# A change to a kernel

A Trainium2 kernel in Tile for eight cores. Each change is traced through the code before it is run; then its result is given, and at the end why.

## The inputs

From the reference program:

~~~python
kernel_name = 'mk_perceiver_d1_seqx_r2_e9bed4'
~~~

The reference program's inputs, by name, type and shape, before any split over the cores:

~~~text
x: bfloat16 [4, 128, 512]
ctx_1024: bfloat16 [4, 2048, 512]
L0_xattn_Wq: bfloat16 [512, 1024]
L0_xattn_bq: bfloat16 [1024]
L0_xattn_Wk: bfloat16 [512, 1024]
L0_xattn_bk: bfloat16 [1024]
L0_xattn_Wv: bfloat16 [512, 1024]
L0_xattn_bv: bfloat16 [1024]
L0_xattn_Wo: bfloat16 [1024, 512]
L0_xattn_bo: bfloat16 [512]
L0_attn_head_mask: bfloat16 [16]
L0_attn_qkv_w: bfloat16 [1536, 512]
L0_attn_qkv_b: bfloat16 [1536]
L0_attn_fc_w: bfloat16 [512, 512]
L0_attn_fc_b: bfloat16 [512]
L0_ffn_sim_matrix: bfloat16 [512, 16]
L0_ffn_gates: bfloat16 [16]
L0_ffn_q_proj: bfloat16 [16, 512, 128]
L0_ffn_k_proj: bfloat16 [16, 512, 128]
L0_ffn_v_proj: bfloat16 [16, 512, 128]
L0_ffn_o_proj: bfloat16 [16, 128, 512]
~~~

## The kernel

This version passes the check below.

~~~python
import numpy as np
from concourse import mybir, bass
from concourse.masks import make_identity
from concourse.replica_groups import get_cc_xor_peer_info
from concourse.kernels.custom_comms.operand import DstId, remote_transfer
BF = mybir.dt.bfloat16
F32 = mybir.dt.float32
I32 = mybir.dt.int32
AF = mybir.ActivationFunctionType
ALU = mybir.AluOpType
AX = mybir.AxisListType
ET = mybir.EngineType
GROUPS = [list(range(8))]
def input_shard_spec():
    b = ("core_a", "core_b")
    return {
        "x": (b, None, None),
        "ctx_1024": (b, None, None),
        "L0_xattn_Wq": (None, "hbm"),
        "L0_xattn_bq": ("hbm",),
        "L0_xattn_Wk": (None, "hbm"),
        "L0_xattn_bk": ("hbm",),
        "L0_xattn_Wv": (None, "hbm"),
        "L0_xattn_bv": ("hbm",),
        "L0_xattn_Wo": ("hbm", None),
        "L0_attn_head_mask": ("hbm",),
        "L0_attn_qkv_w": ("hbm", None),
        "L0_attn_qkv_b": ("hbm",),
        "L0_attn_fc_w": (None, "hbm"),
        "L0_ffn_q_proj": (None, None, "hbm"),
        "L0_ffn_k_proj": (None, None, "hbm"),
        "L0_ffn_v_proj": (None, None, "hbm"),
        "L0_ffn_o_proj": (None, None, "hbm"),
    }
def kernel(tc, ins, outs):
    nc = tc.nc
    V, A, PE, G = nc.vector, nc.scalar, nc.tensor, nc.gpsimd
    x, ctx = ins["x"], ins["ctx_1024"]
    i = {k.replace("L0_", ""): v[(slice(None),) * len(v.shape)] for k, v in ins.items()}
    out = outs[0][:, :, :]
    with tc.sbuf_pool(name="c", bufs=1) as cp, nc.allow_non_contiguous_dma(reason="small bias loads"):
        pools = [cp]
        def T(name, shape, dt=BF):
            return pools[-1].tile(shape, dt, name=name)
        s1 = tc.sbuf_pool(name="s1", bufs=1, side=None)
        s1p = s1.__enter__()
        x_sb = T("x_sb", [128, 512])
        wk = s1p.tile([128, 4, 512], BF, name="wk")
        wq = s1p.tile([128, 4, 512], BF, name="wq")
        wv = s1p.tile([128, 4, 512], BF, name="wv")
        wo = T("wo", [128, 4, 512])
        cT = s1p.tile([128, 4, 2048], BF, name="cT")
        r4 = lambda w: w.rearrange("(c p) n -> p c n", p=128)
        wkr = r4(i["xattn_Wk"])
        nc.sync.dma_start_transpose(out=cT[:, :, 0:512], in_=ctx[0, 0:512, :])
        nc.scalar.dma_start(out=wk[:, :, 0:256], in_=wkr[:, :, 0:256])
        nc.scalar.dma_start(out=x_sb[:], in_=x[0])
        nc.scalar.dma_start(out=wk[:, :, 256:512], in_=wkr[:, :, 256:512])
        nc.scalar.dma_start(out=wq[:], in_=r4(i["xattn_Wq"]))
        nc.scalar.dma_start(out=wv[:], in_=r4(i["xattn_Wv"]))
        for g in range(1, 4):
            nc.sync.dma_start_transpose(out=cT[:, :, g * 512:(g + 1) * 512], in_=ctx[0, g * 512:(g + 1) * 512, :])
        eps5, eps12 = T("eps5", [128, 1], F32), T("eps12", [128, 1], F32)
        V.memset(eps5[:], 1e-5)
        V.memset(eps12[:], 1e-12)
        junk = T("junk", [128, 1], F32)
        zeros = T("zeros", [128, 512])
        V.memset(zeros[:], 0.0)
        one1 = T("one1", [1, 128])
        V.memset(one1[:], 1.0)
        half1 = T("half1", [1, 128])
        V.memset(half1[:], 0.5)
        def rowload(name, ap, n):
            t = T(name + "_r", [1, n])
            G.dma_start(out=t[:], in_=ap.unsqueeze(0))
            return t
        bk_r = rowload("bk", i["xattn_bk"], 512)
        bq_r = rowload("bq", i["xattn_bq"], 512)
        ident = T("ident", [128, 128])
        make_identity(nc, ident[:])
        sim_b = T("sim_b", [128, 4, 16])
        G.dma_start(out=sim_b[:], in_=i["ffn_sim_matrix"].rearrange("(p c) e -> p c e", c=4))
        gat_r = rowload("gat", i["ffn_gates"], 16)
        bvB = s1p.tile([128, 512], BF, name="bvB")
        G.dma_start(out=bvB[:], in_=i["xattn_bv"].unsqueeze(0).to_broadcast([128, 512]))
        qkvb_r = rowload("qkvb", i["attn_qkv_b"], 768)
        hm_r = rowload("hm", i["attn_head_mask"], 8)
        bo_r = rowload("bo", i["xattn_bo"], 512)
        fcb_r = rowload("fcb", i["attn_fc_b"], 512)
        identf = T("identf", [128, 128], F32)
        G.tensor_copy(identf[:], ident[:])
        cmask = T("cmask", [128, 128])
        G.memset(cmask[:], 0.0)
        G.affine_select(out=cmask[:], in_=cmask[:], compare_op=ALU.is_ge, fill=-1e30, base=0,
                        pattern=[[-1, 128]], channel_multiplier=1)
        ones = T("ones", [128, 128], F32)
        G.memset(ones[:], 1.0)
        rep = T("rep", [128, 8], F32)
        BIG = 3e38
        G.memset(rep[:], -BIG)
        simf = T("simf", [128, 4, 16], F32)
        G.tensor_copy(simf[:], sim_b[:])
        sq = T("sq", [128, 4, 16], F32)
        G.tensor_tensor(out=sq[:], in0=simf[:], in1=simf[:], op=ALU.mult)
        qkvb_p = T("qkvb_p", [1, 2, 3, 128])
        for a in range(2):
            G.tensor_copy(qkvb_p[:, a].rearrange("o j (r k) -> o j r k", r=4),
                          qkvb_r[:, a * 384:(a + 1) * 384].rearrange("o (r j k) -> o j r k", r=4, j=3))
        hm_p = T("hm_p", [1, 8, 32])
        G.tensor_copy(hm_p[:], hm_r[:].unsqueeze(2).to_broadcast([1, 8, 32]))
        hmf = hm_p[:].rearrange("o h k -> o (h k)")
        wqkvT = T("wqkvT", [128, 4, 768])
        fcT = T("fcT", [128, 2, 512])
        wqk = T("wqk", [128, 2, 4, 256])
        w5 = wqkvT[:].rearrange("p c (h j k) -> p c h j k", h=8, j=3)
        W3 = [T("w3" + nm, [128, 16, 4, 64]) for nm in ("q", "k", "v")]
        wo3 = T("wo3", [128, 16, 256])
        par = nc.sync.partition_id() % 2
        late = []
        late.append(lambda: nc.sync.dma_start_transpose(out=wqkvT[:], in_=i["attn_qkv_w"][:, :]))
        late.append(lambda: (nc.sync.dma_start(out=wo[:], in_=r4(i["xattn_Wo"])),
                             nc.sync.dma_start_transpose(out=fcT[:], in_=i["attn_fc_w"][:, :])))
        def w3load(j, qt):
            nm = "qkv"[j]
            nc.sync.dma_start(out=W3[j][:, qt * 4:qt * 4 + 4],
                              in_=i[f"ffn_{nm}_proj"][qt * 4:qt * 4 + 4].rearrange("e (p c) h -> p e c h", c=4))
        def woload(hh):
            for own in range(2):
                row0 = par * 64 if own == 0 else 64 - par * 64
                nc.sync.dma_start(out=wo3[64 * own:64 * own + 64, 8 * hh:8 * hh + 8, :],
                                  in_=i["ffn_o_proj"][8 * hh:8 * hh + 8, bass.ds(row0, 64), :].rearrange("e h n -> h e n"))
        for qt in range(0, 4, 2):
            for j in range(2):
                late.append(lambda j=j, qt=qt: (w3load(j, qt), w3load(j, qt + 1)))
        late.append(lambda: (w3load(2, 0), w3load(2, 1)))
        late.append(lambda: (w3load(2, 2), w3load(2, 3), woload(0), woload(1)))
        def rsqrt(dst, src, scale, eps, n=2, V=V):
            nm, sh = dst.tensor.name, list(dst.shape)
            v = T("rv_" + nm, sh, F32)
            h = T("rh_" + nm, sh, F32)
            a = T("ra_" + nm, sh, F32)
            V.tensor_scalar(out=v[:], in0=src, scalar1=scale, scalar2=eps, op0=ALU.mult, op1=ALU.add)
            V.tensor_scalar(out=h[:], in0=src, scalar1=-0.5 * scale, scalar2=-0.5 * eps, op0=ALU.mult, op1=ALU.add)
            V.tensor_scalar(out=dst.bitcast(I32), in0=v[:].bitcast(I32), scalar1=-0.5, scalar2=float(0x5F3759DF),
                            op0=ALU.mult, op1=ALU.add)
            for _ in range(n):
                V.tensor_tensor(out=a[:], in0=dst, in1=dst, op=ALU.mult)
                V.tensor_tensor(out=a[:], in0=a[:], in1=h[:], op=ALU.mult)
                V.tensor_scalar(out=a[:], in0=a[:], scalar1=1.5, scalar2=None, op0=ALU.add)
                V.tensor_tensor(out=dst, in0=a[:], in1=dst, op=ALU.mult)
        def rsqrt1(dst, src, scale, eps, n=2, V=V):
            nm = dst.tensor.name
            v = T("rv_" + nm, [128, 1], F32)
            h = T("rh_" + nm, [128, 1], F32)
            a = T("ra_" + nm, [128, 1], F32)
            V.tensor_scalar(out=v[:], in0=src, scalar1=scale, scalar2=eps, op0=ALU.mult, op1=ALU.add)
            V.tensor_scalar(out=h[:], in0=src, scalar1=-0.5 * scale, scalar2=-0.5 * eps, op0=ALU.mult, op1=ALU.add)
            V.tensor_scalar(out=dst.bitcast(I32), in0=v[:].bitcast(I32), scalar1=-0.5, scalar2=float(0x5F3759DF),
                            op0=ALU.mult, op1=ALU.add)
            for _ in range(n):
                V.scalar_tensor_tensor(out=a[:], in0=dst, scalar=dst, in1=h[:], op0=ALU.mult, op1=ALU.mult)
                V.scalar_tensor_tensor(out=dst, in0=a[:], scalar=1.5, in1=dst, op0=ALU.add, op1=ALU.mult)
        def layernorm(src, dst, act=False):
            st = T(f"st_{dst.tensor.name}", [128, 6], F32)
            mv = T(f"mv_{dst.tensor.name}", [128, 2], F32)
            rs = T(f"rs_{dst.tensor.name}", [128, 1], F32)
            V.bn_stats(out=st[:], in_=src)
            V.bn_aggr(out=mv[:], in_=st[:])
            if act:
                sd = T(f"sd_{dst.tensor.name}", [128, 1], F32)
                A.activation(sd[:], mv[:, 1:2], AF.Sqrt, bias=eps5[:])
                A.activation(junk[:], sd[:], AF.Exp, scale=-1.0)
                V.reciprocal(rs[:], sd[:])
            else:
                rsqrt1(rs[:], mv[:, 1:2], 1.0, 1e-5)
            V.tensor_scalar(out=dst, in0=src, scalar1=mv[:, 0:1], scalar2=rs[:], op0=ALU.subtract, op1=ALU.mult)
            return mv, rs
        r1 = T("r1", [128, 512])
        r2 = T("r2", [128, 512])
        r3 = T("r3", [64, 256])
        r3v = T("r3v", [128, 64])
        fin = T("fin", [128, 8, 256])
        xp = T("xp", [128, 512], F32)
        p1 = T("p1", [128, 512])
        qkvb = T("qkvb", [128, 2, 3], F32)
        hm = T("hm", [128, 2], F32)
        hm2 = T("hm2", [128, 2], F32)
        hmvb = T("hmvb", [128, 2], F32)
        simn = T("simn", [128, 4, 16], F32)
        sn = T("sn", [128, 16], F32)
        sg = T("sg", [128, 16], F32)
        pools.append(s1p)
        bqk = T("bqk", [128, 8], F32)
        KT = T("KT", [128, 4, 2048])
        Vt = T("Vt", [128, 16, 512])
        negM = T("negM", [128, 4, 8], F32)
        lsum = T("lsum", [128, 4, 8], F32)
        QT = T("QT", [128, 4, 128])
        h1 = T("h1", [128, 512])
        h1T = T("h1T", [128, 4, 128])
        PT = [T(f"PTs{n}", [128, 16, 128]) for n in range(8)]
        acc = T("acc", [128, 8, 64], F32)
        accb = T("accb", [128, 8, 64])
        o3 = T("o3", [128, 8, 64])
        wg = T("wg", [128, 4, 8], F32)
        OT = T("OT", [128, 4, 128])
        with tc.psum_pool(name="ps1", bufs=1) as pp:
            def pj(shape=[128, 512], dt=F32):
                return pp.tile(shape, dt, name="pj", tag="pj", bufs=3)
            def evac(dve, out_, in_, bias=None):
                if dve:
                    if bias is None:
                        V.tensor_copy(out_, in_)
                    else:
                        V.tensor_scalar(out=out_, in0=in_, scalar1=bias, scalar2=None, op0=ALU.add)
                else:
                    if bias is None:
                        A.copy(out_, in_)
                    else:
                        A.activation(out_, in_, AF.Identity, bias=bias)
            def ktile(g, m):
                ps = pj()
                for c in range(4):
                    PE.matmul(ps[:], wk[:, c, m * 128:(m + 1) * 128], cT[:, c, g * 512:(g + 1) * 512],
                              start=(c == 0), stop=(c == 3))
                evac(m % 2 == 0, KT[:, m, g * 512:(g + 1) * 512], ps[:], bqk[:, 4 + m:5 + m])
            def vtile(kt, dve=True):
                ps = pj()
                for c in range(4):
                    PE.matmul(ps[:], cT[:, c, kt * 128:(kt + 1) * 128], wv[:, c, :], start=(c == 0), stop=(c == 3))
                evac(dve, Vt[:, kt, :], ps[:])
            def sbank():
                return pp.tile([128, 512], F32, name="s", tag="s", bufs=5)
            def visit(g, hf):
                n = g * 2 + hf
                Pb = s1p.tile([128, 4, 512], BF, name="Pb", tag="Pb", bufs=5)
                ss = []
                for k in range(4):
                    m, r = hf * 2 + k // 2, k % 2
                    s = sbank()
                    PE.matmul(s[:], QT[64 * r:64 * r + 64, m, :], KT[64 * r:64 * r + 64, m, g * 512:(g + 1) * 512],
                              start=True, stop=True)
                    ss.append(s)
                for k in range(4):
                    h = hf * 4 + k
                    V.tensor_reduce(out=negM[:, g, h:h + 1], in_=ss[k][:], axis=AX.X, op=ALU.max, negate=True)
                    A.activation(Pb[:, k, :], ss[k][:], AF.Exp, bias=negM[:, g, h:h + 1], accum_out=lsum[:, g, h:h + 1])
                nc.sync.dma_start_transpose(out=PT[n][:], in_=Pb[:].rearrange("p a b -> p (a b)"))
                late.pop(0)()
            def av(g):
                o = [sbank(), sbank()]
                for h in range(8):
                    for j in range(4):
                        PE.matmul(o[h // 4][:, (h % 4) * 64:(h % 4) * 64 + 64], PT[g * 2 + h // 4][:, (h % 4) * 4 + j, :],
                                  Vt[:, g * 4 + j, h * 64:(h + 1) * 64], start=(j == 0), stop=(j == 3))
                return o
            def wmul(dst, o, g, b):
                V.tensor_tensor(out=dst, in0=o[b][:, 0:256].rearrange("p (h d) -> p h d", d=64),
                                in1=wg[:, g, 4 * b:4 * b + 4].unsqueeze(2).to_broadcast([128, 4, 64]), op=ALU.mult)
            def merge(g, o):
                for b in range(2):
                    hs = slice(4 * b, 4 * b + 4)
                    tmp = s1p.tile([128, 4, 64], F32, name="otmp", tag="otmp", bufs=3)
                    wmul(tmp[:], o, g, b)
                    prev = bvB[:].rearrange("p (h d) -> p h d", d=64) if g == 0 else acc
                    G.tensor_tensor(out=(accb if g == 2 else acc)[:, hs, :], in0=prev[:, hs, :], in1=tmp[:], op=ALU.add)
            def qtrans():
                pt = pj([128, 512], BF)
                for c in range(4):
                    PE.transpose(pt[:, c * 128:(c + 1) * 128], h1[:, c * 128:(c + 1) * 128], ident[:])
                V.tensor_copy(h1T[:].rearrange("p a b -> p (a b)"), pt[:])
            def qproj():
                ps = pj()
                for m in range(4):
                    for c in range(4):
                        PE.matmul(ps[:, m * 128:(m + 1) * 128], wq[:, c, m * 128:(m + 1) * 128], h1T[:, c, :],
                                  start=(c == 0), stop=(c == 3))
                for m in range(4):
                    V.tensor_scalar(out=QT[:, m, :], in0=ps[:, m * 128:(m + 1) * 128], scalar1=bqk[:, m:m + 1],
                                    scalar2=0.125, op0=ALU.add, op1=ALU.mult)
            def col(ps, k, row):
                PE.matmul(ps[:, k:k + 1], row, one1[:, 0:1], start=True, stop=True)
            K, VV, S = ktile, vtile, visit
            with tc.manual_schedule(engines={ET.PE, ET.SP}):
                ps = pj()
                for _ in range(10):
                    PE.matmul(ps[:], zeros[:, 0:128], zeros[:], start=True, stop=True)
                layernorm(x_sb[:], h1[:])
                ps0 = [pj(), pj()]
                for m in range(2):
                    for c in range(4):
                        PE.matmul(ps0[m][:], wk[:, c, m * 128:(m + 1) * 128], cT[:, c, 0:512], start=(c == 0), stop=(c == 3))
                ps = pj()
                for m in range(4):
                    col(ps, m, bq_r[:, m * 128:(m + 1) * 128])
                    col(ps, 4 + m, bk_r[:, m * 128:(m + 1) * 128])
                V.tensor_copy(bqk[:], ps[:, 0:8])
                for m in range(2):
                    evac(m == 0, KT[:, m, 0:512], ps0[m][:], bqk[:, 4 + m:5 + m])
                K(0, 2); K(0, 3); qtrans(); VV(0); qproj(); VV(1); S(0, 0)
                K(1, 0); K(1, 1); S(0, 1)
                ps = pj()
                PE.matmul(ps[:, 0:16], one1[:], gat_r[:], start=True, stop=True)
                A.activation(sg[:], ps[:, 0:16], AF.Exp, scale=-1.0)
                K(1, 2); K(1, 3); VV(2); S(1, 0)
                K(2, 0); K(2, 1); VV(3); S(1, 1)
                K(2, 2); K(2, 3); VV(4); S(2, 0)
                K(3, 0); K(3, 1); VV(5); S(2, 1)
                K(3, 2); K(3, 3); VV(6); S(3, 0)
                VV(7); VV(8, False); S(3, 1)
                nm = T("nm", [128, 8], F32)
                V.tensor_reduce(out=nm[:], in_=negM[:].rearrange("p g h -> p h g"), axis=AX.X, op=ALU.min)
                V.tensor_tensor(out=wg[:], in0=nm[:].unsqueeze(1).to_broadcast([128, 4, 8]), in1=negM[:], op=ALU.subtract)
                A.activation(wg[:], wg[:], AF.Exp)
                lw = T("lw", [128, 4, 8], F32)
                V.tensor_tensor(out=lw[:], in0=wg[:], in1=lsum[:], op=ALU.mult)
                rsum = T("rsum", [128, 8], F32)
                V.tensor_reduce(out=rsum[:], in_=lw[:].rearrange("p g h -> p h g"), axis=AX.X, op=ALU.add)
                V.reciprocal(rsum[:], rsum[:])
                V.tensor_tensor(out=wg[:], in0=wg[:], in1=rsum[:].unsqueeze(1).to_broadcast([128, 4, 8]), op=ALU.mult)
                VV(9); VV(10, False)
                merge(0, av(0))
                VV(11); VV(12, False)
                merge(1, av(1))
                VV(13); VV(14, False)
                merge(2, av(2))
                pv2 = [pj(), pj()]
                for b in range(2):
                    for c in range(4):
                        PE.matmul(pv2[b][:, 0:256], cT[:, c, 15 * 128:16 * 128], wv[:, c, 256 * b:256 * b + 256],
                                  start=(c == 0), stop=(c == 3))
                    evac(b == 0, Vt[:, 15, 256 * b:256 * b + 256], pv2[b][:, 0:256])
                for j in range(2):
                    G.tensor_copy(wqk[:, j].rearrange("p c (h k) -> p c h k", h=8), w5[:, :, :, j, :])
                pw = [sbank(), sbank()]
                for b in range(2):
                    n0 = 256 * b
                    PE.matmul(pw[b][:, 0:256], half1[:], bo_r[:, n0:n0 + 256], start=True, stop=False)
                o = av(3)
                pt = [pj(), pj()]
                for b in range(2):
                    wmul(o3[:, 4 * b:4 * b + 4, :], o, 3, b)
                for b in range(2):
                    for c in range(2):
                        for q, src_ in enumerate((accb, o3)):
                            PE.matmul(pt[b][:, c * 128:(c + 1) * 128],
                                      src_[:, 4 * b + 2 * c:4 * b + 2 * c + 2, :].rearrange("p h d -> p (h d)"), ident[:],
                                      start=(q == 0), stop=(q == 1))
                    evac(b == 1, OT[:, 2 * b:2 * b + 2, :].rearrange("p a b -> p (a b)"), pt[b][:, 0:256])
                for ch in range(2):
                    for b in range(2):
                        n0 = 256 * b
                        for c in range(2 * ch, 2 * ch + 2):
                            PE.matmul(pw[b][:, 0:256], OT[:, c, :], wo[:, c, n0:n0 + 256], start=False, stop=(c == 3))
                for b in range(2):
                    A.copy(p1[:, 256 * b:256 * b + 256], pw[b][:, 0:256])
                for b in range(2):
                    n0 = 256 * b
                    V.tensor_tensor(out=xp[:, n0:n0 + 256], in0=pw[b][:, 0:256], in1=x_sb[:, n0:n0 + 256], op=ALU.add)
        pools.pop()
        s1.__exit__(None, None, None)
        with tc.sbuf_pool(name="tl", bufs=1, reuse_waits="tile") as tl, \
                tc.psum_pool(name="ps2", bufs=1, reuse_waits="tile") as pp, \
                tc.manual_schedule(engines={ET.PE}), \
                tc.collective(replica_groups=GROUPS, shared_outs=[r1[:], r2[:], r3[:], r3v[:], fin[:]], sems=6) as cc:
            pools.append(tl)
            def pt1(shape=[128, 512], dt=F32):
                return pp.tile(shape, dt, name="t", tag="t", bufs=7)
            dm = pp.tile([128, 512], F32, name="dm")
            def warm(n, cols=512):
                for _ in range(n):
                    PE.matmul(dm[:, 0:cols], zeros[:, 0:128], zeros[:, 0:cols], start=True, stop=True)
            def pair_send(k, pairs):
                n = len(pairs)
                for arm in tc.SwitchCoreId([ET.Pool], n=512):
                    pi = get_cc_xor_peer_info(arm.logical, 1, node_id_4=arm.node_id_4)
                    bits = [q for q in range(16) if pi.peer_dma_mask >> q & 1]
                    tot = len(bits)
                    masks = [sum(1 << q for q in bits[p * len(bits) // n:(p + 1) * len(bits) // n]) for p in range(n)]
                    cc.remote_dma_fused([remote_transfer(
                        dst_ids=[DstId(rid=pi.peer_routing_id, pnc=pi.peer_pid)], dma_engine_mask=mask,
                        remote_sem=cc.sems[k].sem, src=src, dst=dst) for mask, (dst, src) in zip(masks, pairs)])
                cc.wait_inc(cc.sems[k], tot, acquire=[d for d, _ in pairs])
            pair_send(0, [(r1[:], p1[:])])
            x1 = T("x1", [128, 512], F32)
            V.tensor_tensor(out=x1[:], in0=xp[:], in1=r1[:], op=ALU.add)
            ps = pt1()
            for a in range(2):
                for j in range(3):
                    PE.matmul(ps[:, a * 3 + j:a * 3 + j + 1], qkvb_p[:, a, j, :], one1[:, 0:1], start=True, stop=True)
                PE.matmul(ps[:, 6 + a:7 + a], hmf[:, a * 128:(a + 1) * 128], one1[:, 0:1], start=True, stop=True)
            for c in range(4):
                PE.matmul(ps[:, 16:32], ones[:], sq[:, c, :], start=(c == 0), stop=(c == 3))
            A.copy(qkvb[:].rearrange("p a j -> p (a j)"), ps[:, 0:6])
            A.copy(hm[:], ps[:, 6:8])
            A.copy(sn[:], ps[:, 16:32])
            A.activation(sn[:], sn[:], AF.Sqrt, bias=eps12[:])
            warm(7)
            G.tensor_tensor(out=hm2[:], in0=hm[:], in1=hm[:], op=ALU.mult)
            G.tensor_scalar(out=hm2[:], in0=hm2[:], scalar1=float(1.0 / np.sqrt(32.0)), scalar2=None, op0=ALU.mult)
            G.tensor_tensor(out=hmvb[:], in0=hm[:], in1=qkvb[:, :, 2], op=ALU.mult)
            rsn = T("rsn", [128, 16], F32)
            V.reciprocal(rsn[:], sn[:])
            G.tensor_tensor(out=simn[:], in0=simf[:], in1=rsn[:].unsqueeze(1).to_broadcast([128, 4, 16]), op=ALU.mult)
            simH, simL = T("simH", [128, 4, 16]), T("simL", [128, 4, 16])
            G.tensor_copy(simH[:], simn[:])
            G.tensor_tensor(out=simL[:], in0=simn[:], in1=simH[:], op=ALU.subtract)
            G.tensor_scalar(out=sg[:], in0=sg[:], scalar1=1.0, scalar2=None, op0=ALU.add)
            h2 = T("h2", [128, 512])
            layernorm(x1[:], h2[:], act=True)
            h2T = T("h2T", [128, 4, 128])
            pt = pt1([128, 512], BF)
            for c in range(4):
                PE.transpose(pt[:, c * 128:(c + 1) * 128], h2[:, c * 128:(c + 1) * 128], ident[:])
            V.tensor_copy(h2T[:].rearrange("p a b -> p (a b)"), pt[:])
            warm(1)
            qT2 = T("qT2", [128, 2, 128])
            kT2 = T("kT2", [128, 2, 128])
            v2 = T("v2", [128, 8, 33])
            G.memset(v2[:, :, 32:33], 1.0)
            for a in range(2):
                for j, dst in ((0, qT2), (1, kT2)):
                    ps = pt1()
                    for c in range(4):
                        PE.matmul(ps[:, 0:128], wqk[:, j, c, a * 128:(a + 1) * 128], h2T[:, c, :], start=(c == 0), stop=(c == 3))
                    if j == 0:
                        V.tensor_scalar(out=dst[:, a, :], in0=ps[:, 0:128], scalar1=qkvb[:, a, 0:1], scalar2=hm2[:, a:a + 1],
                                        op0=ALU.add, op1=ALU.mult)
                    else:
                        A.activation(dst[:, a, :], ps[:, 0:128], AF.Identity, bias=qkvb[:, a, 1:2])
            negm2 = T("negm2", [128, 2, 4], F32)
            P2 = T("P2", [128, 2, 4, 128])
            PT2 = T("PT2", [128, 2, 4, 128])
            rs2 = T("rs2", [128, 2, 4], F32)
            o2n = T("o2n", [128, 2, 128], F32)
            o2T = T("o2T", [128, 2, 128])
            def scores(a):
                ss = [pt1() for _ in range(4)]
                for r in range(4):
                    PE.matmul(ss[r][:, 0:128], qT2[32 * r:32 * r + 32, a, :], kT2[32 * r:32 * r + 32, a, :],
                              start=True, stop=True, tile_position=(32 * r, 0))
                for r in range(4):
                    V.tensor_reduce(out=negm2[:, a, r:r + 1], in_=ss[r][:, 0:128], axis=AX.X, op=ALU.max, negate=True)
                    A.activation(P2[:, a, r, :], ss[r][:, 0:128], AF.Exp, bias=negm2[:, a, r:r + 1])
            def ptrans(a, b):
                pt = pt1([128, 512], BF)
                for r in range(2):
                    PE.transpose(pt[:, r * 128:r * 128 + 128], P2[:, a, 2 * b + r, :], ident[:])
                (A.copy if a + b == 2 else V.tensor_copy)(PT2[:, a, 2 * b:2 * b + 2, :].rearrange("p r k -> p (r k)"),
                                                          pt[:, 0:256])
            def av2(a):
                o2 = pt1()
                for r in range(4):
                    PE.matmul(o2[:, r * 33:r * 33 + 33], PT2[:, a, r, :], v2[:, a * 4 + r, :], start=True, stop=True)
                o2v = o2[:, 0:132].rearrange("p (h d) -> p h d", d=33)
                V.reciprocal(rs2[:, a, :], o2v[:, :, 32])
                V.tensor_tensor(out=o2n[:, a, :].rearrange("p (h d) -> p h d", h=4), in0=o2v[:, :, 0:32],
                                in1=rs2[:, a, :].unsqueeze(2).to_broadcast([128, 4, 32]), op=ALU.mult)
            def otrans(a):
                pt = pt1()
                PE.transpose(pt[:, 0:128], o2n[:, a, :], identf[:])
                if a == 0:
                    A.activation(o2T[:, a, :], pt[:, 0:128], AF.Identity, bias=hmvb[:, a:a + 1], scale=hm[:, a:a + 1])
                else:
                    V.tensor_scalar(out=o2T[:, a, :], in0=pt[:, 0:128], scalar1=hm[:, a:a + 1], scalar2=hmvb[:, a:a + 1],
                                    op0=ALU.mult, op1=ALU.add)
            scores(0)
            psv = pt1()
            for c in range(4):
                PE.matmul(psv[:, 0:256], h2T[:, c, :], w5[:, c, :, 2, :], start=(c == 0), stop=(c == 3))
            scores(1)
            ps = [pt1(), pt1()]
            V.tensor_copy(v2[:, :, 0:32], psv[:, 0:256].rearrange("p (h d) -> p h d", h=8))
            for b in range(2):
                PE.matmul(ps[b][:, 0:256], half1[:], fcb_r[:, 256 * b:256 * b + 256], start=True, stop=False)
            warm(3)
            ptrans(0, 0)
            ptrans(0, 1)
            warm(1)
            ptrans(1, 0)
            ptrans(1, 1)
            av2(0)
            warm(1)
            av2(1)
            warm(1)
            otrans(0)
            warm(1)
            otrans(1)
            for a in range(2):
                for b in range(2):
                    PE.matmul(ps[b][:, 0:256], o2T[:, a, :], fcT[:, a, 256 * b:256 * b + 256], start=False, stop=(a == 1))
            p2 = T("p2", [128, 512])
            A.copy(p2[:, 0:256], ps[0][:, 0:256])
            V.tensor_copy(p2[:, 256:512], ps[1][:, 0:256])
            warm(6)
            pair_send(1, [(r2[:], p2[:])])
            x2 = T("x2", [128, 512], F32)
            for b in range(2):
                V.tensor_tensor(out=xp[:, 256 * b:256 * b + 256], in0=x1[:, 256 * b:256 * b + 256], in1=ps[b][:, 0:256], op=ALU.add)
            s2 = T("s2", [128, 1], F32)
            V.scalar_tensor_tensor(out=x2[:], in0=xp[:], scalar=0.0, in1=r2[:], op0=ALU.add, op1=ALU.add, accum_out=s2[:])
            h3 = T("h3", [128, 4, 128], F32)
            V.tensor_scalar(out=h3[:], in0=x2[:].rearrange("t (p c) -> t c p", c=4), scalar1=512.0, scalar2=s2[:],
                            op0=ALU.mult, op1=ALU.subtract)
            st3 = T("st3", [128, 6], F32)
            mv3 = T("mv3", [128, 2], F32)
            V.bn_stats(out=st3[:], in_=x2[:])
            V.bn_aggr(out=mv3[:], in_=st3[:])
            x2h = T("x2h", [128, 256], F32)
            gpar = nc.gpsimd.partition_id() % 2
            G.tensor_copy(x2h[:], x2[:, bass.ds(gpar * 256, 256)])
            h3T = T("h3T", [128, 4, 128])
            h3L = T("h3L", [128, 4, 128])
            pt = [pt1(), pt1()]
            for c in range(4):
                PE.transpose(pt[c // 2][:, (c % 2) * 128:(c % 2) * 128 + 128], h3[:, c, :], identf[:])
            cp3 = lambda eng, dst, b: eng(dst[:, 2 * b:2 * b + 2, :].rearrange("p a b -> p (a b)"), pt[b][:, 0:256])
            cp3(V.tensor_copy, h3T, 0)
            cp3(A.copy, h3T, 1)
            for b in range(2):
                hv = h3T[:, 2 * b:2 * b + 2, :].rearrange("p a b -> p (a b)")
                V.tensor_tensor(out=h3L[:, 2 * b:2 * b + 2, :].rearrange("p a b -> p (a b)"), in0=pt[b][:, 0:256], in1=hv,
                                op=ALU.subtract)
            warm(1)
            V5 = 512.0 * 512.0
            rn = T("rn", [128, 1], F32)
            rsqrt1(rn[:], mv3[:, 1:2], (512.0 + 1e-12) * V5, 1e-17 * V5)
            rs = T("rs", [128, 1], F32)
            rsqrt1(rs[:], mv3[:, 1:2], V5, 1e-5 * V5)
            irs = T("irs", [128, 1], F32)
            V.reciprocal(irs[:], rs[:])
            V.reciprocal(sg[:], sg[:])
            Yqk = T("Yqk", [128, 16, 128])
            Yv = T("Yv", [128, 16, 64])
            psl = pt1()
            def ybank(j, eh, eng):
                ps = pt1()
                for c in range(4):
                    PE.matmul(ps[:], h3T[:, c, :], W3[j][:, eh * 8:eh * 8 + 8, c, :], start=(c == 0), stop=(c == 3))
                dst = Yv[:, eh * 8:eh * 8 + 8, :] if j == 2 else Yqk[:, eh * 8:eh * 8 + 8, 64 * j:64 * j + 64]
                eng(dst, ps[:].rearrange("p (e h) -> p e h", h=64))
            ybank(0, 0, A.copy)
            for q, (l_, r_) in enumerate(((h3T, simH), (h3T, simL), (h3L, simH))):
                for c in range(4):
                    PE.matmul(psl[:, 0:16], l_[:, c, :], r_[:, c, :], start=(q + c == 0), stop=(q == 2 and c == 3))
            ybank(1, 0, A.copy)
            ybank(0, 1, A.copy)
            ybank(1, 1, A.copy)
            L = T("L", [128, 16], F32)
            V.scalar_tensor_tensor(out=L[:], in0=psl[:, 0:16], scalar=rn[:], in1=sg[:], op0=ALU.mult, op1=ALU.subtract)
            m8 = T("m8", [128, 8], F32)
            V.max(out=m8[:], in_=L[:])
            V.tensor_copy(rep[:, 0:2], m8[:, 0:2])
            L2 = T("L2", [128, 16], F32)
            ngm = T("ngm", [128, 1], F32)
            V.tensor_scalar(out=ngm[:], in0=m8[:, 0:1], scalar1=0.0, scalar2=-1.0, op0=ALU.max, op1=ALU.mult)
            gt = T("gt", [128, 16], F32)
            V.tensor_scalar(out=gt[:], in0=L[:], scalar1=0.0, scalar2=None, op0=ALU.max)
            ex = T("ex", [128, 16], F32)
            A.activation(ex[:], gt[:], AF.Exp, bias=ngm[:])
            V.match_replace(out=L2[:], in_to_replace=rep[:], in_values=L[:], imm_value=BIG)
            fb = T("fb", [128, 16], F32)
            inact = T("inact", [128, 1], F32)
            V.tensor_scalar(out=inact[:], in0=m8[:, 0:1], scalar1=0.0, scalar2=None, op0=ALU.is_le)
            V.tensor_scalar(out=fb[:], in0=L2[:], scalar1=BIG, scalar2=inact[:], op0=ALU.is_equal, op1=ALU.mult)
            msk = T("msk", [128, 16], F32)
            V.scalar_tensor_tensor(out=msk[:], in0=L[:], scalar=0.0, in1=fb[:], op0=ALU.is_gt, op1=ALU.add)
            ssum = T("ssum", [128, 1], F32)
            V.tensor_tensor(out=ex[:], in0=ex[:], in1=msk[:], op=ALU.mult)
            V.tensor_reduce(out=ssum[:], in_=ex[:], axis=AX.X, op=ALU.add)
            rw = T("rw", [128, 16], F32)
            V.reciprocal(ssum[:], ssum[:])
            V.tensor_scalar(out=rw[:], in0=ex[:], scalar1=ssum[:], scalar2=rs[:], op0=ALU.mult, op1=ALU.mult)
            diag = T("diag", [128, 16, 128])
            for e in range(16):
                (G if e % 5 == 4 else V).tensor_scalar(out=diag[:, e, :], in0=ident[:], scalar1=rw[:, e:e + 1], scalar2=None,
                                                      op0=ALU.mult)
            ybank(2, 0, A.copy)
            ybank(2, 1, V.tensor_copy)
            qk3 = T("qk3", [64, 256])
            v3 = T("v3", [128, 64])
            pqk, pv = pt1(), pt1()
            for e in range(16):
                PE.matmul(pqk[:, 0:128], Yqk[:, e, :], diag[:, e, :], start=(e == 0), stop=(e == 15))
            A.mul(qk3[:, 0:128], pqk[0:64, 0:128], float(1.0 / np.sqrt(128.0)))
            A.copy(qk3[:, 128:256], pqk[64:128, 0:128])
            for e in range(16):
                PE.matmul(pv[:, 0:64], diag[:, e, :], Yv[:, e, :], start=(e == 0), stop=(e == 15))
            V.tensor_copy(v3[:], pv[:, 0:64])
            pair_send(2, [(r3[:], qk3[:]), (r3v[:], v3[:])])
            warm(4)
            pss = pt1()
            PE.matmul(pss[:, 0:128], ident[:], cmask[:], start=True, stop=False)
            PE.matmul(pss[:, 0:128], qk3[:, 0:128], qk3[:, 128:256], start=False, stop=False)
            PE.matmul(pss[:, 0:128], r3[:, 0:128], r3[:, 128:256], start=False, stop=True)
            warm(2)
            negm3 = T("negm3", [128, 1], F32)
            V.tensor_reduce(out=negm3[:], in_=pss[:, 0:128], axis=AX.X, op=ALU.max, negate=True)
            P3 = T("P3", [128, 128])
            sum3 = T("sum3", [128, 1], F32)
            A.activation(P3[:], pss[:, 0:128], AF.Exp, bias=negm3[:], accum_out=sum3[:])
            V.reciprocal(sum3[:], sum3[:])
            pt = pt1([128, 512], BF)
            PE.transpose(pt[:, 0:128], P3[:], ident[:])
            warm(1)
            PT3 = T("PT3", [128, 128])
            V.tensor_copy(PT3[:], pt[:, 0:128])
            pao = pt1()
            PE.matmul(pao[:, 0:64], PT3[:], v3[:], start=True, stop=True)
            PE.matmul(pao[:, 64:128], PT3[:], r3v[:], start=True, stop=True)
            warm(1)
            ao = T("ao", [128, 128])
            V.tensor_scalar(out=ao[:], in0=pao[:, 0:128], scalar1=sum3[:], scalar2=irs[:], op0=ALU.mult,
                            op1=ALU.mult)
            Z = T("Z", [128, 16, 128])
            cols = [(0, 128), (128, 192), (192, 256)]
            pf = [T(f"pf{q}", [128, n1 - n0]) for q, (n0, n1) in enumerate(cols)]
            po = [pt1() for _ in cols]
            def zpiece(e0, e1, eng):
                pz = pt1()
                n = (e1 - e0) * 128
                PE.matmul(pz[:, 0:n], ao[:], diag[:, e0:e1, :], start=True, stop=True)
                eng(Z[:, e0:e1, :].rearrange("p a t -> p (a t)"), pz[:, 0:n])
            def oproj(q, e0, e1):
                n0, n1 = cols[q]
                for e in range(e0, e1):
                    PE.matmul(po[q][:, 0:n1 - n0], Z[:, e, :], wo3[:, e, n0:n1], start=(e == 0), stop=(e == 15))
            zpiece(0, 2, A.copy)
            zpiece(2, 4, V.tensor_copy)
            zpiece(4, 8, A.copy)
            zpiece(8, 12, V.tensor_copy)
            oproj(0, 0, 4)
            zpiece(12, 16, A.copy)
            oproj(0, 4, 16)
            incs = []
            for q, (n0, n1) in enumerate(cols):
                if q > 0:
                    oproj(q, 0, 16)
                V.tensor_tensor(out=pf[q][:], in0=po[q][:, 0:n1 - n0], in1=x2h[:, n0:n1], op=ALU.add)
                incs.append(cc.remote_dma_broadcast_einops(fin[:, :, n0:n1], pf[q][:], remote_sem=cc.sems[3 + q],
                                                           repeat="R p f -> S p R f"))
            for q, (n0, n1) in enumerate(cols):
                cc.wait_inc(cc.sems[3 + q], incs[q], acquire=[fin[:, :, n0:n1]])
            nc.sync.dma_start(out=out.rearrange("b t (two f) -> t b two f", two=2),
                              in_=fin[:].rearrange("p (b two) f -> p b two f", two=2))
~~~

## The check

Each version is built for the chip and then run in the instruction-level simulator with its race detector on. The run must end, and the outputs must be finite and agree with the reference within bounds. A version can fail by a data race, a semaphore race, a deadlock, NaN or inf, wrong values, a read of memory that it has not written, or a refusal by the build. The simulator fills memory that was never written with NaN and refuses most reads of bytes that still belong to an earlier tile. Tile gives a tile its slot at its first write; tiles of one tag take their slots in the order in which the code first writes them, while other ready work may be reordered; a deadlock over slots is found when the kernel is built.

## Change 1, to the kernel above

~~~diff
--- before.py
+++ after.py
@@ -38,7 +38,8 @@
     x, ctx = ins["x"], ins["ctx_1024"]
     i = {k.replace("L0_", ""): v[(slice(None),) * len(v.shape)] for k, v in ins.items()}
     out = outs[0][:, :, :]
-    with tc.sbuf_pool(name="c", bufs=1) as cp, nc.allow_non_contiguous_dma(reason="small bias loads"):
+    with tc.sbuf_pool(name="c", bufs=1) as cp, tc.psum_pool(name="psA", bufs=1) as pa, \
+            nc.allow_non_contiguous_dma(reason="small bias loads"):
         pools = [cp]
         def T(name, shape, dt=BF):
             return pools[-1].tile(shape, dt, name=name)
@@ -175,12 +176,14 @@
                 rsqrt1(rs[:], mv[:, 1:2], 1.0, 1e-5)
             V.tensor_scalar(out=dst, in0=src, scalar1=mv[:, 0:1], scalar2=rs[:], op0=ALU.subtract, op1=ALU.mult)
             return mv, rs
+        perm = lambda ap, b: ap.rearrange("t (p c) -> t c p", c=4)[:, 2 * b:2 * b + 2, :]
+        fold = lambda ap: ap[:, 0:256].rearrange("t (c p) -> t c p", c=2)
         r1 = T("r1", [128, 512])
-        r2 = T("r2", [128, 512])
+        r2 = T("r2", [128, 516])
         r3 = T("r3", [64, 256])
         r3v = T("r3v", [128, 64])
+        OT = T("OT", [128, 4, 128])
         fin = T("fin", [128, 8, 256])
-        xp = T("xp", [128, 512], F32)
         p1 = T("p1", [128, 512])
         qkvb = T("qkvb", [128, 2, 3], F32)
         hm = T("hm", [128, 2], F32)
@@ -203,7 +206,6 @@
         accb = T("accb", [128, 8, 64])
         o3 = T("o3", [128, 8, 64])
         wg = T("wg", [128, 4, 8], F32)
-        OT = T("OT", [128, 4, 128])
         with tc.psum_pool(name="ps1", bufs=1) as pp:
             def pj(shape=[128, 512], dt=F32):
                 return pp.tile(shape, dt, name="pj", tag="pj", bufs=3)
@@ -229,8 +231,12 @@
                 for c in range(4):
                     PE.matmul(ps[:], cT[:, c, kt * 128:(kt + 1) * 128], wv[:, c, :], start=(c == 0), stop=(c == 3))
                 evac(dve, Vt[:, kt, :], ps[:])
-            def sbank():
-                return pp.tile([128, 512], F32, name="s", tag="s", bufs=5)
+            turn = [0]
+            def sbank(which=None):
+                if which is None:
+                    which = turn[0] % 5 < 2
+                    turn[0] += 1
+                return (pa if which else pp).tile([128, 512], F32, name="s", tag="s", bufs=2 if which else 3)
             def visit(g, hf):
                 n = g * 2 + hf
                 Pb = s1p.tile([128, 4, 512], BF, name="Pb", tag="Pb", bufs=5)
@@ -322,41 +328,51 @@
                 merge(0, av(0))
                 VV(11); VV(12, False)
                 merge(1, av(1))
-                VV(13); VV(14, False)
-                merge(2, av(2))
+                VV(13)
+                def av1(g, o, h, c0):
+                    for j in range(4):
+                        PE.matmul(o[:, c0:c0 + 64], PT[g * 2 + h // 4][:, (h % 4) * 4 + j, :],
+                                  Vt[:, g * 4 + j, h * 64:(h + 1) * 64], start=(j == 0), stop=(j == 3))
+                o2_ = [sbank(False), sbank(False)]
+                for h in range(4):
+                    av1(2, o2_[0], h, 64 * h)
+                VV(14, False)
                 pv2 = [pj(), pj()]
-                for b in range(2):
+                for b, (n0, n1) in enumerate(((0, 384), (384, 512))):
                     for c in range(4):
-                        PE.matmul(pv2[b][:, 0:256], cT[:, c, 15 * 128:16 * 128], wv[:, c, 256 * b:256 * b + 256],
+                        PE.matmul(pv2[b][:, 0:n1 - n0], cT[:, c, 15 * 128:16 * 128], wv[:, c, n0:n1],
                                   start=(c == 0), stop=(c == 3))
-                    evac(b == 0, Vt[:, 15, 256 * b:256 * b + 256], pv2[b][:, 0:256])
+                    evac(b == 0, Vt[:, 15, n0:n1], pv2[b][:, 0:n1 - n0])
+                for h in range(4, 8):
+                    av1(2, o2_[1], h, 64 * (h - 4))
+                merge(2, o2_)
                 for j in range(2):
                     G.tensor_copy(wqk[:, j].rearrange("p c (h k) -> p c h k", h=8), w5[:, :, :, j, :])
-                pw = [sbank(), sbank()]
+                pw = [sbank(True), sbank(True)]
                 for b in range(2):
-                    n0 = 256 * b
-                    PE.matmul(pw[b][:, 0:256], half1[:], bo_r[:, n0:n0 + 256], start=True, stop=False)
-                o = av(3)
-                pt = [pj(), pj()]
-                for b in range(2):
-                    wmul(o3[:, 4 * b:4 * b + 4, :], o, 3, b)
-                for b in range(2):
-                    for c in range(2):
-                        for q, src_ in enumerate((accb, o3)):
-                            PE.matmul(pt[b][:, c * 128:(c + 1) * 128],
-                                      src_[:, 4 * b + 2 * c:4 * b + 2 * c + 2, :].rearrange("p h d -> p (h d)"), ident[:],
-                                      start=(q == 0), stop=(q == 1))
-                    evac(b == 1, OT[:, 2 * b:2 * b + 2, :].rearrange("p a b -> p (a b)"), pt[b][:, 0:256])
-                for ch in range(2):
+                    PE.matmul(pw[b][:, 0:256], half1[:], perm(bo_r[:], b), start=True, stop=False)
+                parts = ((0, 4), (4, 6), (6, 8))
+                o = [sbank(False) for _ in parts]
+                for q, (h0, h1_) in enumerate(parts):
+                    for h in range(h0, h1_):
+                        av1(3, o[q], h, 64 * (h - h0))
+                for q, (h0, h1_) in enumerate(parts):
+                    V.tensor_tensor(out=o3[:, h0:h1_, :], in0=o[q][:, 0:64 * (h1_ - h0)].rearrange("p (h d) -> p h d", d=64),
+                                    in1=wg[:, 3, h0:h1_].unsqueeze(2).to_broadcast([128, h1_ - h0, 64]), op=ALU.mult)
+                pt = [pj() for _ in parts]
+                for q, (h0, h1_) in enumerate(parts):
+                    for c in range(h0 // 2, h1_ // 2):
+                        for k, src_ in enumerate((accb, o3)):
+                            PE.matmul(pt[q][:, (c - h0 // 2) * 128:(c - h0 // 2 + 1) * 128],
+                                      src_[:, 2 * c:2 * c + 2, :].rearrange("p h d -> p (h d)"), ident[:],
+                                      start=(k == 0), stop=(k == 1))
+                    evac(q == 1, OT[:, h0 // 2:h1_ // 2, :].rearrange("p a b -> p (a b)"), pt[q][:, 0:64 * (h1_ - h0)])
+                for q, (h0, h1_) in enumerate(parts):
                     for b in range(2):
-                        n0 = 256 * b
-                        for c in range(2 * ch, 2 * ch + 2):
-                            PE.matmul(pw[b][:, 0:256], OT[:, c, :], wo[:, c, n0:n0 + 256], start=False, stop=(c == 3))
-                for b in range(2):
-                    A.copy(p1[:, 256 * b:256 * b + 256], pw[b][:, 0:256])
-                for b in range(2):
-                    n0 = 256 * b
-                    V.tensor_tensor(out=xp[:, n0:n0 + 256], in0=pw[b][:, 0:256], in1=x_sb[:, n0:n0 + 256], op=ALU.add)
+                        for c in range(h0 // 2, h1_ // 2):
+                            PE.matmul(pw[b][:, 0:256], OT[:, c, :], perm(wo[:, c, :], b), start=False, stop=(c == 3))
+                A.copy(p1[:, 0:256], pw[0][:, 0:256])
+                V.tensor_copy(p1[:, 256:512], pw[1][:, 0:256])
         pools.pop()
         s1.__exit__(None, None, None)
         with tc.sbuf_pool(name="tl", bufs=1, reuse_waits="tile") as tl, \
@@ -365,7 +381,7 @@
                 tc.collective(replica_groups=GROUPS, shared_outs=[r1[:], r2[:], r3[:], r3v[:], fin[:]], sems=6) as cc:
             pools.append(tl)
             def pt1(shape=[128, 512], dt=F32):
-                return pp.tile(shape, dt, name="t", tag="t", bufs=7)
+                return pp.tile(shape, dt, name="t", tag="t", bufs=5)
             dm = pp.tile([128, 512], F32, name="dm")
             def warm(n, cols=512):
                 for _ in range(n):
@@ -382,8 +398,14 @@
                         remote_sem=cc.sems[k].sem, src=src, dst=dst) for mask, (dst, src) in zip(masks, pairs)])
                 cc.wait_inc(cc.sems[k], tot, acquire=[d for d, _ in pairs])
             pair_send(0, [(r1[:], p1[:])])
-            x1 = T("x1", [128, 512], F32)
-            V.tensor_tensor(out=x1[:], in0=xp[:], in1=r1[:], op=ALU.add)
+            def x1sum(bank, b):
+                PE.matmul(bank[:, 0:256], one1[:], perm(bo_r[:], b), start=True, stop=False)
+                for c in range(4):
+                    PE.matmul(bank[:, 0:256], OT[:, c, :], perm(wo[:, c, :], b), start=False, stop=False)
+                PE.matmul(bank[:, 0:256], ident[:], perm(x_sb[:], b), start=False, stop=False)
+            px = [pt1(), pt1()]
+            for b in range(2):
+                x1sum(px[b], b)
             ps = pt1()
             for a in range(2):
                 for j in range(3):
@@ -395,7 +417,14 @@
             A.copy(hm[:], ps[:, 6:8])
             A.copy(sn[:], ps[:, 16:32])
             A.activation(sn[:], sn[:], AF.Sqrt, bias=eps12[:])
-            warm(7)
+            warm(1)
+            for b in range(2):
+                PE.matmul(px[b][:, 0:256], ident[:], r1[:, 256 * b:256 * b + 256], start=False, stop=True)
+            px2 = [pa.tile([128, 512], F32, name="s", tag="s", bufs=2) for _ in range(2)]
+            for b in range(2):
+                x1sum(px2[b], b)
+                PE.matmul(px2[b][:, 0:256], ident[:], r1[:, 256 * b:256 * b + 256], start=False, stop=False)
+            warm(1)
             G.tensor_tensor(out=hm2[:], in0=hm[:], in1=hm[:], op=ALU.mult)
             G.tensor_scalar(out=hm2[:], in0=hm2[:], scalar1=float(1.0 / np.sqrt(32.0)), scalar2=None, op0=ALU.mult)
             G.tensor_tensor(out=hmvb[:], in0=hm[:], in1=qkvb[:, :, 2], op=ALU.mult)
@@ -407,7 +436,22 @@
             G.tensor_tensor(out=simL[:], in0=simn[:], in1=simH[:], op=ALU.subtract)
             G.tensor_scalar(out=sg[:], in0=sg[:], scalar1=1.0, scalar2=None, op0=ALU.add)
             h2 = T("h2", [128, 512])
-            layernorm(x1[:], h2[:], act=True)
+            st2 = T("st2", [128, 2, 6], F32)
+            mv2 = T("mv2", [128, 2], F32)
+            for b in range(2):
+                V.bn_stats(out=st2[:, b, :], in_=px[b][:, 0:256])
+            V.bn_aggr(out=mv2[:], in_=st2[:].rearrange("p a b -> p (a b)"))
+            nmean = T("nmean", [128, 1], F32)
+            V.tensor_scalar(out=nmean[:], in0=mv2[:, 0:1], scalar1=-1.0, scalar2=None, op0=ALU.mult)
+            rs_2 = T("rs_2", [128, 1], F32)
+            A.activation(rs_2[:], mv2[:, 1:2], AF.Sqrt, bias=eps5[:])
+            hc1 = T("hc1", [128, 256], F32)
+            A.activation(hc1[:], px[1][:, 0:256], AF.Identity, bias=nmean[:])
+            V.reciprocal(rs_2[:], rs_2[:])
+            V.tensor_scalar(out=perm(h2[:], 0), in0=fold(px[0]), scalar1=mv2[:, 0:1], scalar2=rs_2[:], op0=ALU.subtract,
+                            op1=ALU.mult)
+            A.mul(perm(h2[:], 1), fold(hc1), rs_2[:])
+            A.activation(junk[:], h2[:, 511:512], AF.Exp, scale=0.0)
             h2T = T("h2T", [128, 4, 128])
             pt = pt1([128, 512], BF)
             for c in range(4):
@@ -468,47 +512,55 @@
             psv = pt1()
             for c in range(4):
                 PE.matmul(psv[:, 0:256], h2T[:, c, :], w5[:, c, :, 2, :], start=(c == 0), stop=(c == 3))
+            V.tensor_copy(v2[:, :, 0:32], psv[:, 0:256].rearrange("p (h d) -> p h d", h=8))
             scores(1)
-            ps = [pt1(), pt1()]
-            V.tensor_copy(v2[:, :, 0:32], psv[:, 0:256].rearrange("p (h d) -> p h d", h=8))
-            for b in range(2):
-                PE.matmul(ps[b][:, 0:256], half1[:], fcb_r[:, 256 * b:256 * b + 256], start=True, stop=False)
-            warm(3)
             ptrans(0, 0)
             ptrans(0, 1)
+            av2(0)
             warm(1)
             ptrans(1, 0)
             ptrans(1, 1)
-            av2(0)
             warm(1)
             av2(1)
-            warm(1)
             otrans(0)
-            warm(1)
+            ps = [pt1(), pt1()]
+            for b in range(2):
+                PE.matmul(ps[b][:, 0:256], half1[:], perm(fcb_r[:], b), start=True, stop=False)
+            for b in range(2):
+                PE.matmul(ps[b][:, 0:256], o2T[:, 0, :], perm(fcT[:, 0, :], b), start=False, stop=False)
             otrans(1)
-            for a in range(2):
-                for b in range(2):
-                    PE.matmul(ps[b][:, 0:256], o2T[:, a, :], fcT[:, a, 256 * b:256 * b + 256], start=False, stop=(a == 1))
-            p2 = T("p2", [128, 512])
-            A.copy(p2[:, 0:256], ps[0][:, 0:256])
-            V.tensor_copy(p2[:, 256:512], ps[1][:, 0:256])
-            warm(6)
+            for b in range(2):
+                PE.matmul(ps[b][:, 0:256], o2T[:, 1, :], perm(fcT[:, 1, :], b), start=False, stop=True)
+            p2 = T("p2", [128, 516])
+            sums = lambda t, b: t[:, 512 + 2 * b:514 + 2 * b].bitcast(F32)
+            A.activation(p2[:, 0:256], ps[0][:, 0:256], AF.Copy, accum_out=sums(p2, 0))
+            V.scalar_tensor_tensor(out=p2[:, 256:512], in0=ps[1][:, 0:256], scalar=1.0, in1=zeros[:, 0:256], op0=ALU.mult,
+                                   op1=ALU.add, accum_out=sums(p2, 1))
+            for b in range(2):
+                PE.matmul(px2[b][:, 0:256], one1[:], perm(fcb_r[:], b), start=False, stop=False)
+                for a in range(2):
+                    PE.matmul(px2[b][:, 0:256], o2T[:, a, :], perm(fcT[:, a, :], b), start=False, stop=False)
+            warm(3)
             pair_send(1, [(r2[:], p2[:])])
-            x2 = T("x2", [128, 512], F32)
-            for b in range(2):
-                V.tensor_tensor(out=xp[:, 256 * b:256 * b + 256], in0=x1[:, 256 * b:256 * b + 256], in1=ps[b][:, 0:256], op=ALU.add)
-            s2 = T("s2", [128, 1], F32)
-            V.scalar_tensor_tensor(out=x2[:], in0=xp[:], scalar=0.0, in1=r2[:], op0=ALU.add, op1=ALU.add, accum_out=s2[:])
+            nsum = T("nsum", [128, 1], F32)
+            V.scalar_tensor_tensor(out=nsum[:], in0=mv2[:, 0:1], scalar=-512.0, in1=sums(p2, 0), op0=ALU.mult, op1=ALU.subtract)
+            V.tensor_tensor(out=nsum[:], in0=nsum[:], in1=sums(p2, 1), op=ALU.subtract)
+            for b in range(2):
+                PE.matmul(px2[b][:, 0:256], ident[:], r2[:, 256 * b:256 * b + 256], start=False, stop=True)
+            V.scalar_tensor_tensor(out=nsum[:], in0=nsum[:], scalar=sums(r2, 0), in1=sums(r2, 1), op0=ALU.subtract,
+                                   op1=ALU.subtract)
             h3 = T("h3", [128, 4, 128], F32)
-            V.tensor_scalar(out=h3[:], in0=x2[:].rearrange("t (p c) -> t c p", c=4), scalar1=512.0, scalar2=s2[:],
-                            op0=ALU.mult, op1=ALU.subtract)
-            st3 = T("st3", [128, 6], F32)
+            V.tensor_scalar(out=h3[:, 0:2, :], in0=fold(px2[0]), scalar1=512.0, scalar2=nsum[:], op0=ALU.mult, op1=ALU.add)
+            A.activation(h3[:, 2:4, :], fold(px2[1]), AF.Identity, bias=nsum[:], scale=512.0)
+            st3 = T("st3", [128, 2, 6], F32)
             mv3 = T("mv3", [128, 2], F32)
-            V.bn_stats(out=st3[:], in_=x2[:])
-            V.bn_aggr(out=mv3[:], in_=st3[:])
+            for b in range(2):
+                V.bn_stats(out=st3[:, b, :], in_=px2[b][:, 0:256])
+            V.bn_aggr(out=mv3[:], in_=st3[:].rearrange("p a b -> p (a b)"))
             x2h = T("x2h", [128, 256], F32)
             gpar = nc.gpsimd.partition_id() % 2
-            G.tensor_copy(x2h[:], x2[:, bass.ds(gpar * 256, 256)])
+            G.tensor_scalar(out=x2h[:].rearrange("t (p c) -> t c p", c=4), in0=h3[:, :, bass.ds(gpar * 64, 64)],
+                            scalar1=nsum[:], scalar2=1.0 / 512.0, op0=ALU.subtract, op1=ALU.mult)
             h3T = T("h3T", [128, 4, 128])
             h3L = T("h3L", [128, 4, 128])
             pt = [pt1(), pt1()]
~~~

### Trace

1. Hunks in order.
 - Pool `psA` (`pa`) opens around the whole kernel.
 - `perm` and `fold` are added. `r2` becomes [128,516], `OT` moves to pool `c`, `xp` goes.
 - `sbank` splits tag "s": 2 slots in `pa`, 3 in `pp`.
 - The stage-1 tail is recut: `av1`, `pv2` as 384/128, `pw` in `pa`, three `o` and three `pt` tiles, `p1` in permuted order.
 - Tag "t" drops from 7 to 5.
 - `x1sum` rebuilds x1 in PSUM as `px` and `px2`.
 - The second layernorm is written out.
 - The order around `av2` and `ps` changes; `p2` is [128,516] with fp32 sums; the fc terms go into `px2`.
 - `x2` is replaced by `px2` and `nsum`; `h3`, `mv3` and `x2h` are rebuilt.

2. PSUM banks. Stage 1: 2 (`pa`) + 3 (`pj`) + 3 (`s`) = 8. Tail: 2 + 5 (`t`) + 1 (`dm`) = 8. This fits 16 KiB per partition.

3. Can stage 1 stall on slots? Eight visits take turns 0..31: the first is pa,pa,pp,pp, the second pp,pa,pa,pp. Each tile is freed by its own reduce and exp. `av(0)` takes turns 32, 33 (both pp); `av(1)` takes 34 (pp) and 35 (pa). `o2_` takes two pp slots, freed by `merge(2, o2_)`. `pw` then holds both pa slots, and `o` holds three pp slots until the `o3` multiplies, whose operands (`wg`) are ready. `pt` needs three `pj` slots, freed by earlier evacuations. No cycle exists.

4. Tag "t" with 5 slots. `px` holds 2 and the small `ps` 1; the h2 transpose comes after these can drain. `scores(0)` takes 4 and `psv` 1; `V.tensor_copy(v2...)` now precedes `scores(1)`, and the reads of all five depend on nothing later, so all five drain. Around the output projection: `otrans(0)` one, `ps` two, `otrans(1)` one. Router: `pt` two, one `ybank`, `psl`. At the end, four `pz` tiles pass before `po[0]` is written, and `po` holds three at most. `px2` waits for the `p1` copies of `pw`, which depend on nothing later. The slot question closes.

5. Accumulation bits. `px2[b]` starts with `start=True` on columns 0:256 and stays open over the second attention. Each `px2` tile has a bank of its own and no other start goes there. The group survives to `stop=True` with r2.

6. Column order. `perm(.., b)` on 512 columns gives [K,2,128], i.e. c = 2b, 2b+1 over p, 256 columns. `p1` and `r1` use the same order, so adding `r1[:, 256*b:...]` through `ident` matches bank b. `perm(h2[:], 1)` writes back at 4p+c, so both halves fill h2 before the transposes. For x2h, `h3[:, :, bass.ds(gpar * 64, 64)]` covers columns 256·gpar to +255, and (h3 − nsum)/512 recovers x2. The layout holds.

7. Operand legality. Each Vector instruction has at most one PSUM tensor: `p2`'s second half takes PSUM `ps[1]` with SBUF `zeros`; `h3` and bn_stats take one. GpSimd's x2h reads only `h3` and `nsum`, both SBUF. `sums` starts at byte 1024 or 1028, 4-byte aligned. Sums at 512:516 are written before `pair_send(1, ...)` and are carried by the 516-column transfer. `A.mul` with `rs_2[:]` is a [P,1] scale, which ScalarE takes.

8. Removed names. `xp`, `x1`, `x2` and `s2` have no reader left in the printed lines. `OT` is declared before `pools.append(s1p)`, so it sits in `c` and outlives the s1 pool for `x1sum`. `bo_r`, `wo`, `x_sb`, `fcb_r` and `fcT` are in `c` too.

9. Values of x1. Before, `pw[b]` held 0.5·bo + own Wo part, `xp = pw + x_sb`, and x1 = xp + r1, with r1 = 0.5·bo + peer part. Total: 1.0·bo. After, p1 still comes from `PE.matmul(pw[b][:, 0:256], half1[:], perm(bo_r[:], b), start=True...)`, so r1 still carries 0.5·bo. But `x1sum` opens with `PE.matmul(bank[:, 0:256], one1[:], perm(bo_r[:], b), ...)`, and `V.memset(one1[:], 1.0)`. So x1 = x + 1.0·bo + own + 0.5·bo + peer: 1.5·bo. Does any later line take 0.5·bo away? None does; `px` and `px2` both hold the surplus.

10. The same for fc. p2 uses `half1[:], perm(fcb_r[:], b)`, so r2 brings 0.5·fcb. `px2` adds `one1[:], perm(fcb_r[:], b)`, giving 1.5·fcb. The mean shows the intended amount: `nsum` subtracts `sums(p2, ...)` and `sums(r2, ...)`, which together contain 1.0·fcb. So h3 = 512·x2 + nsum is also left uncentred by 256·mean(fcb)·2 = 512·0.5·mean(fcb).

11. Effect. x2 is too large by 0.5·bo + 0.5·fcb plus what the shifted h2 changes, and x2h carries that straight into `pf` and the output. The cosine routing sees the shift too. The fault vanishes only if both biases are zero, or if half of them falls under the bound. The input generator is not printed, and neither are the bounds.

12. Ordering. The `px` reads by Vector and Scalar and the `r1`/`r2` reads after `acquire` are tracked by Tile. `r2` grows equally on all cores. The semaphores for `pair_send` are unchanged: `tot` still counts peer engines.

13. Weighing. Slots, banks, layout and operands close. What remains is the bias counted one and a half times, in two places, on every schedule. It gives finite wrong values unless the drawn biases are zero or small. The forecast is wrong values, with that doubt kept.

Verdict before the run: it gives wrong values (chance of passing: 40 in 100).

### Result

The version produced NaN or inf.

~~~text
concourse.bass_interp.WorkerFailure: Worker process crashed during simulation: 1 (exit code 1), 5 (exit code 1), 6 (exit code 1)
Worker 1 raised bass_rust.NonfiniteError: p2_1579 has 2 nan elements, 0.0030281007751937986%
(The other workers' errors are in this exception's `raised`, and on stderr.)
~~~

## Trying a fix

Worker 1 reports 2 NaN elements in `p2`, 0.0030281% of 128 × 516 = 66048 bf16 elements. The change's `sums` bitcasts columns 512:516 to two fp32 words and lets `accum_out` write them. Read as bf16, each word's low half is mantissa bits; where its exponent field is all ones, a finite sum shows NaN. With 256 such halves per core, a few hits are likely. As long as `p2[:]` is sent through its bf16 view, the send must carry real bf16 numbers, preferably without losing the sum's precision. A rounded part plus its remainder fits the same four columns and the same transfer. Separately, trace steps 9 and 10 hold: `one1` in `x1sum` and in the fc term counts each bias 1.5 times; `half1` restores one.

~~~diff
--- before.py
+++ after.py
@@ -400,5 +400,5 @@
             pair_send(0, [(r1[:], p1[:])])
             def x1sum(bank, b):
-                PE.matmul(bank[:, 0:256], one1[:], perm(bo_r[:], b), start=True, stop=False)
+                PE.matmul(bank[:, 0:256], half1[:], perm(bo_r[:], b), start=True, stop=False)
                 for c in range(4):
                     PE.matmul(bank[:, 0:256], OT[:, c, :], perm(wo[:, c, :], b), start=False, stop=False)
@@ -533,10 +533,12 @@
                 PE.matmul(ps[b][:, 0:256], o2T[:, 1, :], perm(fcT[:, 1, :], b), start=False, stop=True)
             p2 = T("p2", [128, 516])
-            sums = lambda t, b: t[:, 512 + 2 * b:514 + 2 * b].bitcast(F32)
-            A.activation(p2[:, 0:256], ps[0][:, 0:256], AF.Copy, accum_out=sums(p2, 0))
+            sm2 = T("sm2", [128, 2], F32)
+            A.activation(p2[:, 0:256], ps[0][:, 0:256], AF.Copy, accum_out=sm2[:, 0:1])
             V.scalar_tensor_tensor(out=p2[:, 256:512], in0=ps[1][:, 0:256], scalar=1.0, in1=zeros[:, 0:256], op0=ALU.mult,
-                                   op1=ALU.add, accum_out=sums(p2, 1))
-            for b in range(2):
-                PE.matmul(px2[b][:, 0:256], one1[:], perm(fcb_r[:], b), start=False, stop=False)
+                                   op1=ALU.add, accum_out=sm2[:, 1:2])
+            V.tensor_copy(p2[:, 512:514], sm2[:])
+            V.tensor_tensor(out=p2[:, 514:516], in0=sm2[:], in1=p2[:, 512:514], op=ALU.subtract)
+            for b in range(2):
+                PE.matmul(px2[b][:, 0:256], half1[:], perm(fcb_r[:], b), start=False, stop=False)
                 for a in range(2):
                     PE.matmul(px2[b][:, 0:256], o2T[:, a, :], perm(fcT[:, a, :], b), start=False, stop=False)
@@ -544,10 +546,11 @@
             pair_send(1, [(r2[:], p2[:])])
             nsum = T("nsum", [128, 1], F32)
-            V.scalar_tensor_tensor(out=nsum[:], in0=mv2[:, 0:1], scalar=-512.0, in1=sums(p2, 0), op0=ALU.mult, op1=ALU.subtract)
-            V.tensor_tensor(out=nsum[:], in0=nsum[:], in1=sums(p2, 1), op=ALU.subtract)
+            V.scalar_tensor_tensor(out=nsum[:], in0=mv2[:, 0:1], scalar=-512.0, in1=sm2[:, 0:1], op0=ALU.mult, op1=ALU.subtract)
+            V.tensor_tensor(out=nsum[:], in0=nsum[:], in1=sm2[:, 1:2], op=ALU.subtract)
             for b in range(2):
                 PE.matmul(px2[b][:, 0:256], ident[:], r2[:, 256 * b:256 * b + 256], start=False, stop=True)
-            V.scalar_tensor_tensor(out=nsum[:], in0=nsum[:], scalar=sums(r2, 0), in1=sums(r2, 1), op0=ALU.subtract,
-                                   op1=ALU.subtract)
+            rsm = T("rsm", [128, 1], F32)
+            V.tensor_reduce(out=rsm[:], in_=r2[:, 512:516], axis=AX.X, op=ALU.add)
+            V.tensor_tensor(out=nsum[:], in0=nsum[:], in1=rsm[:], op=ALU.subtract)
             h3 = T("h3", [128, 4, 128], F32)
             V.tensor_scalar(out=h3[:, 0:2, :], in0=fold(px2[0]), scalar1=512.0, scalar2=nsum[:], op0=ALU.mult, op1=ALU.add)
~~~

Every column of `p2` now holds a finite bf16 value. The remainder keeps roughly sixteen bits of each sum, far finer than the 512-fold scaled rows need. `sm2` and `rsm` add only 12 bytes per partition, and no PSUM slot or semaphore changes. The biases again total one each. The main risk is a fault hidden behind the NaN: a race around `r2` or the long `px2` group, or routing near a tie that leaves the bounds. Passing is more likely than not. Chance of passing: 80 in 100.

The patched version passed the check.

The run confirms that the patched kernel builds, stays finite and agrees with the reference; it was not run on a chip. As to the NaN, the patch only quiets the check: the sums still cross with `p2`, now as a bf16 part and its remainder instead of raw fp32 bits. The `half1` hunks are a separate correction of a real miscount. The change is kept, at the price of two small Vector writes before the send. The `half1` hunks were not tested alone. It is the rounded part and the remainder together that keep roughly sixteen bits of each sum, not the remainder alone. "Must carry real bf16 numbers" is a demand of the check only, and only for a read through the bf16 view. "A few hits are likely" should read about one; "only 12 bytes" is data, as each tile is padded to 32 bytes. Of step 10, the 1.5 count holds, its last equation does not.

## Why change 1 failed

The test for NaN and infinity runs on operands that are read, a send's source included, in the dtype of the view through which they are read. The message's percentage makes 2 of 66048 elements, which is all of `p2` read as bf16: the send takes `p2[:]` with no bitcast, whatever view wrote the sums. Before the change `p2` was [128, 512] and held only values that had been converted to bf16; the statistics of `x2` stayed in F32 tiles and were never sent. So the send's read tripped the check, not the write through the F32 view.

The biases follow a plain sum: a pair exchange in which each core adds its own half brings one whole bias, so a local term beside the received half must also be a half. `xp` kept that before, because it was built from the same `pw` as `p1`. No run showed whether the surplus would have exceeded the bounds.

On a chip the DMA moves bytes and the sums are read back as F32, so only the checker objects.

The trace in hindsight. Step 7 visited the place: "`sums` starts at byte 1024 or 1028, 4-byte aligned." It tested alignment and that the columns are written and sent, but assumed that fp32 bits may be read through a bf16 view under a NaN check. The `.bitcast(F32)` in `sums` beside the plain `p2[:]` in `pair_send(1, ...)` was the sign to stop at.

Steps 9 and 10 found a true miscount, 1.5 of each bias. The patched version does not have it; `half1` now stands in both places.

Step 10 also equates 256·mean(fcb)·2 with 512·0.5·mean(fcb); the offset of `h3` is 256·mean(fcb). Step 13 ranked only value errors and left out this NaN, which is met earlier.

To carry over. When a change packs fp32 values into a bf16 tile by bitcast, look for a read of those bytes without the bitcast, a send's included, and count the low halves that it makes the simulator judge as bf16: with a few hundred arbitrary ones a NaN pattern is likely even though every fp32 value is finite.
